# A change to a kernel

A Trainium2 kernel in Tile for eight cores. Each change is traced through the code before it is run; then its result is given, and at the end why.

## The kernel

This version passes the check below.

~~~python
from concourse import mybir
from concourse.libnrt import logical_to_physical_core_id, PhysicalAddress
from concourse.replica_groups import get_dma_mask_from_physical
N_CORES = 8
BF = mybir.dt.bfloat16
F32 = mybir.dt.float32
ACT = mybir.ActivationFunctionType
ALU = mybir.AluOpType
EPS = 1e-5
NG = 4
PADW = 272
TAPS = 17
ZW = 32
W8 = ("core_a", "core_b", "hbm")
def input_shard_spec():
    return {"x": (W8, None, None), "adj": (W8, None, None)}
class Plan:
    LAT = {("V", "V"): 127, ("A", "A"): 200, ("P", "P"): 0, ("A", "V"): 152}
    BANKS = 7
    def __init__(self, free):
        self.free = dict(free)
        self.ops = []
        self.maker = {}
        self.given = {}
    def value(self, name, t):
        self.given[name] = t
    def op(self, makes, needs, fn, new=(), uses=(), tail=0, **cost):
        o = dict(makes=makes, needs=needs, fn=fn, new=new, uses=tuple(uses) + tuple(new),
                 tail=tail, cost=cost, n=len(self.ops))
        self.ops.append(o)
        assert makes not in self.maker
        self.maker[makes] = o
    def lat(self, a, b):
        return self.LAT.get((a, b), 190)
    def run(self):
        ops = self.ops
        users, bank_ops = {}, {}
        for o in ops:
            for v in o["needs"]:
                if v in self.maker:
                    users.setdefault(v, []).append(o)
                else:
                    assert v in self.given, v
            for b in o["uses"]:
                bank_ops.setdefault(b, []).append(o)
        def urgency(o):
            if "u" not in o:
                nxt = max((urgency(k) + 170 for k in users.get(o["makes"], ())), default=0)
                o["u"] = max(nxt, o["tail"]) + min(o["cost"].values())
            return o["u"]
        for o in ops:
            urgency(o)
        free = dict(self.free)
        banks = [0] * self.BANKS
        held = {}
        done = {}
        todo = list(ops)
        order = []
        while todo:
            best = None
            cand = []
            for o in todo:
                if any(v in self.maker and v not in done for v in o["needs"]):
                    continue
                if len(o["new"]) > len(banks):
                    continue
                for e in o["cost"]:
                    t = free[e]
                    for v in o["needs"]:
                        if v in done:
                            d, de = done[v]
                            t = max(t, d + self.lat(de, e))
                        else:
                            t = max(t, self.given[v])
                    if o["new"]:
                        t = max(t, sorted(banks)[len(o["new"]) - 1])
                    cand.append((t, e, o))
            assert cand, ("stuck", [o["makes"] for o in todo][:20], list(held))
            t0 = min(c[0] for c in cand)
            first = [c for c in cand if c[0] <= t0 + 60]
            eng = min(first, key=lambda c: c[0])[1]
            here = [c for c in cand if c[1] == eng]
            t1 = min(c[0] for c in here)
            t, e, o = max((c for c in here if c[0] <= t1 + 40), key=lambda c: (c[2]["u"], -c[2]["n"]))
            if len(o["cost"]) > 1:
                t, e, o = min((c for c in cand if c[2] is o), key=lambda c: c[0] + o["cost"][c[1]])
            end = t + o["cost"][e]
            free[e] = end
            done[o["makes"]] = (end, e)
            o["end"] = end
            o["on"] = e
            todo.remove(o)
            order.append((t, len(order), o, e))
            banks.sort()
            for b in o["new"]:
                banks.pop(0)
                held[b] = True
            for b in o["uses"]:
                if all("end" in k for k in bank_ops[b]):
                    banks.append(max(k["end"] + self.lat(k["on"], "P") for k in bank_ops[b]))
                    del held[b]
        order.sort(key=lambda c: (c[0], c[1]))
        return order
def kernel(tc, ins, outs):
    nc = tc.nc
    out = outs[0]
    x, adj = ins["x"], ins["adj"]
    PE, A, V, G, S = nc.tensor, nc.scalar, nc.vector, nc.gpsimd, nc.sync
    def inp(name):
        return ins["L0_gnn_" + name]
    def col(ap, t=None):
        if t is None:
            return ap[:].rearrange("(p o) -> p o", o=1)
        return ap[:].rearrange("(t p) -> p t", p=128)
    with (
        tc.sbuf_pool(name="const", bufs=1) as const,
        tc.psum_pool(name="psum", bufs=8) as psum,
        tc.manual_schedule(),
    ):
        def sb(shape, name, dt=BF):
            return const.tile(shape, dt, name=name)
        def bank(shape, dt=F32):
            return psum.tile(shape, dt, name="bank", tag="bank")
        ident = sb([128, 128], "ident")
        e0 = sb([128, 128], "e0")
        warm = sb([128, 128], "warm")
        x_nat = sb([128, NG, 2, 128], "x_nat")
        adj_nat = sb([128, NG, 2, 256], "adj_nat")
        w2n = sb([128, 128, TAPS], "w2n")
        w2t = sb([128, TAPS, 128], "w2t")
        wc1 = sb([128, 128], "wc1")
        wmg = sb([128, 128], "wmg")
        wse = sb([3, 128], "wse")
        wc1t = sb([128, 128], "wc1t")
        wmgt = sb([128, 128], "wmgt")
        wset = sb([128, 2, 3], "wset")
        wih = sb([128, 3, 256], "wih")
        whh = sb([128, 3, 128], "whh")
        wiht = sb([128, 6, 128], "wiht")
        whht = sb([128, 3, 128], "whht")
        bn = [sb([128, 4], "bnp%d" % i) for i in range(2)]
        rsd = [sb([128, 1], "rsd%d" % i, F32) for i in range(2)]
        bsc = [sb([128, 1], "bsc%d" % i, F32) for i in range(2)]
        bsh = [sb([128, 1], "bsh%d" % i, F32) for i in range(2)]
        bih = sb([128, 3], "bih")
        bhh = sb([128, 3], "bhh")
        brz = sb([128, 2], "brz", F32)
        bhn = sb([128, 1], "bhn", F32)
        bnn = sb([128, 1], "bnn", F32)
        bms = sb([128, 131], "bms")
        junk = sb([1, 8], "junk", F32)
        eps = sb([128, 1], "eps", F32)
        h0 = sb([128, NG, PADW], "h0")
        h1 = sb([128, NG, PADW], "h1")
        hn = sb([128, NG, 2, 128], "hn")
        Z = [sb([128, 2, 3 * ZW], "Z%d" % i) for i in range(2)]
        sp = [sb([128, 2, 2, 3], "sp%d" % i, F32) for i in range(2)]
        sq = [sb([128, 2, 2], "sq%d" % i, F32) for i in range(2)]
        za = [sb([128, 256], "za%d" % i) for i in range(NG)]
        zb = [sb([128, 256], "zb%d" % i) for i in range(2)]
        recv = sb([128, N_CORES, NG, 256], "recv")
        ob = sb([128, NG, 2, 128], "ob")
        def xh(g0):
            return x[g0:g0 + 2].rearrange("g (p c) d -> p g c d", c=2)
        def ah(g0):
            return adj[g0:g0 + 2].rearrange("g (p c) m -> p g c m", c=2)
        V.memset(junk[:], 0.0)
        A.activation(junk[:], junk[:], ACT.Sqrt)
        S.dma_start(x_nat[:, 0:2], xh(0))
        S.dma_start(w2n[:, 0:64], inp("conv2_w")[:, 0:64])
        S.dma_start(wc1[:], inp("conv1_w")[:].rearrange("o i k -> o (i k)"))
        S.dma_start(w2n[:, 64:128], inp("conv2_w")[:, 64:128])
        S.dma_start(bn[0][:, 1:2], col(inp("bn1_g")))
        S.dma_start(wmg[:], inp("w_msg")[:])
        S.dma_start(wse[:], inp("w_se")[:])
        S.dma_start(x_nat[:, 2:4], xh(2))
        S.dma_start(adj_nat[:, 0:2], ah(0))
        S.dma_start(wih[:], inp("w_ih")[:].rearrange("(t p) i -> p t i", p=128))
        S.dma_start(whh[:], inp("w_hh")[:].rearrange("(t p) i -> p t i", p=128))
        S.dma_start(adj_nat[:, 2:4], ah(2))
        V.memset(warm[:], 0.0)
        V.memset(eps[:], EPS)
        V.memset(ident[:], 1.0)
        V.memset(e0[:], 0.0)
        V.memset(e0[0:1, :], 1.0)
        V.memset(bms[:], 0.0)
        for t in (h0, h1):
            V.memset(t[:, :, 0:8], 0.0)
            V.memset(t[:, :, 264:272], 0.0)
        zv = [z[:].rearrange("p c (g k) -> p c g k", k=ZW)[:, :, 0:2] for z in Z]
        for hf in range(2):
            V.memset(Z[hf][:], 0.0)
            V.memset(zv[hf][:, :, :, 18:20], -1.0)
        for t in za + zb:
            V.memset(t[:], 0.0)
        for k, nm in ((0, "v"), (2, "m"), (3, "b")):
            G.dma_start(bn[0][:, k:k + 1], col(inp("bn1_" + nm)))
        G.affine_select(
            out=ident[:], in_=ident[:], pattern=[[-1, 128]], compare_op=ALU.is_equal,
            fill=0.0, base=0, channel_multiplier=1,
        )
        G.dma_start(bms[0:1, 128:131], inp("b_se")[:].rearrange("(o d) -> o d", o=1))
        G.dma_start(bms[0:1, 0:128], inp("b_msg")[:].rearrange("(o d) -> o d", o=1))
        for k, nm in enumerate("vgmb"):
            G.dma_start(bn[1][:, k:k + 1], col(inp("bn2_" + nm)))
        G.dma_start(bih[:], col(inp("b_ih"), 3))
        G.dma_start(bhh[:], col(inp("b_hh"), 3))
        wps = bank([128, 512])
        warm_out = wps[:].rearrange("p (a b) -> p a b", a=4)
        wr = warm[:].unsqueeze(1).to_broadcast([128, 4, 128])
        for _ in range(7):
            PE.matmul(warm_out, warm[:], wr, start=True, stop=True)
        G.tensor_scalar(whh[:, 2], whh[:, 2], 0.5, None, ALU.mult)
        G.tensor_tensor(brz[:], bih[:, 0:2], bhh[:, 0:2], ALU.add)
        G.tensor_scalar(brz[:], brz[:], 0.5, None, ALU.mult)
        G.tensor_scalar(bhn[:], bhh[:, 2:3], 0.5, None, ALU.mult)
        G.tensor_copy(bnn[:], bih[:, 2:3])
        plan = Plan({"P": 12130, "A": 10300, "V": 10350, "G": 18300})
        op = plan.op
        for v, t in (("warm", 10000), ("x0", 11100), ("x1", 11100), ("x2", 13750), ("x3", 13750), ("adj0", 14560), ("adj1", 14560),
                     ("adj2", 16580), ("adj3", 16580), ("wc1", 12200), ("wmg", 13370), ("wse", 13370), ("w2n", 13070),
                     ("bn1", 13200), ("bn1v", 12500), ("bn2", 16900), ("bse", 13370), ("bmsg", 13760),
                     ("wih", 15160), ("whh", 15760), ("gb", 18300)):
            plan.value(v, t)
        B = {}
        copy = {"V": V.tensor_copy, "A": A.copy}
        def chunk(t, c, pad=0):
            return t[:, pad:pad + 256].rearrange("d (p c) -> d c p", c=2)[:, c]
        st = [sb([128, 2, 6], "st%d" % i, F32) for i in range(NG)]
        mv = [sb([128, 2, 2], "mv%d" % i, F32) for i in range(NG)]
        sd = [sb([128, 2], "sd%d" % i, F32) for i in range(NG)]
        rs = [sb([128, 2], "rs%d" % i, F32) for i in range(NG)]
        def layer_norm(g):
            def stats(e, c):
                V.bn_stats(st[g][:, c], x_nat[:, g, c])
            def aggr(e):
                for c in range(2):
                    V.bn_aggr(mv[g][:, c], st[g][:, c])
            def root(e):
                A.activation(sd[g][:], mv[g][:, :, 1], ACT.Sqrt, bias=eps[:])
            def inv(e):
                V.reciprocal(rs[g][:], sd[g][:])
            def norm(e, c):
                V.tensor_scalar(hn[:, g, c], x_nat[:, g, c], mv[g][:, c, 0:1],
                                rs[g][:, c:c + 1], ALU.subtract, ALU.mult)
            def tr(e):
                B["h%d" % g] = bank([128, 2, 128], BF)
                for c in range(2):
                    PE.transpose(B["h%d" % g][:, c], hn[:, g, c], ident[:])
            def relu(e):
                A.activation(h0[:, g, 8:264].rearrange("d (p c) -> d c p", c=2), B["h%d" % g][:], ACT.Relu)
            k = "%d" % g
            for c in range(2):
                op("st%d" % c + k, ["x" + k], lambda e, c=c: stats(e, c), V=202)
            op("mv" + k, ["st0" + k, "st1" + k], aggr, V=200)
            op("sd" + k, ["mv" + k], root, A=190)
            op("rs" + k, ["sd" + k], inv, V=82)
            for c in range(2):
                op("hn%d" % c + k, ["rs" + k], lambda e, c=c: norm(e, c), V=223)
            op("ht" + k, ["hn0" + k, "hn1" + k], tr, new=["h" + k], P=132 if g > 1 else 214)
            op("h0" + k, ["ht" + k], relu, uses=["h" + k], A=264)
        bsd = [sb([128, 1], "bsd%d" % i, F32) for i in range(2)]
        def batch_norm(i, need_v, need):
            def root(e):
                A.activation(bsd[i][:], bn[i][:, 0:1], ACT.Sqrt, bias=eps[:])
            def scale(e):
                V.reciprocal(rsd[i][:], bsd[i][:])
                V.tensor_tensor(bsc[i][:], rsd[i][:], bn[i][:, 1:2], ALU.mult)
            tmp = sb([128, 1], "bnt%d" % i, F32)
            def shift(e):
                V.tensor_tensor(tmp[:], bsc[i][:], bn[i][:, 2:3], ALU.mult)
            def shift2(e):
                V.tensor_tensor(bsh[i][:], bn[i][:, 3:4], tmp[:], ALU.subtract)
            k = "%d" % i
            op("bsd" + k, [need_v], root, A=188)
            op("bsc" + k, ["bsd" + k, need], scale, V=270)
            op("bnt" + k, ["bsc" + k, need], shift, V=69)
            op("bsh" + k, ["bnt" + k], shift2, V=69)
        def small_weights():
            def tr0(e):
                B["wc1"] = bank([128, 128], BF)
                PE.transpose(B["wc1"][:], wc1[:], ident[:])
            def tr1(e):
                B["ws"] = bank([128, 2, 128], BF)
                PE.transpose(B["ws"][:, 0], wmg[:], ident[:])
                PE.transpose(B["ws"][:, 1, 0:4][:, 0:3], wse[:], ident[0:3, 0:3])
            def put_se(e):
                for j in range(2):
                    copy[e](wset[:, j], B["ws"][:, 1, 0:3])
            op("wc1T", ["wc1"], tr0, new=["wc1"], P=107)
            op("wc1t", ["wc1T"], lambda e: copy[e](wc1t[:], B["wc1"][:]), uses=["wc1"], V=131, A=158)
            op("wsT", ["wmg", "wse"], tr1, new=["ws"], P=150)
            op("wset", ["wsT"], put_se, uses=["ws"], V=132, A=110)
            op("wmgt", ["wsT"], lambda e: copy[e](wmgt[:], B["ws"][:, 0]), uses=["ws"], V=131, A=158)
        def w2_block(j, k0, k1):
            b = "w2%d" % j
            def tr(e):
                B[b] = bank([128, 8, 128], BF)
                for k in range(k0, k1):
                    PE.transpose(B[b][:, k - k0], w2n[:, :, k], ident[:])
            op(b + "T", ["w2n"], tr, new=[b], P=62 * (k1 - k0))
            op(b, [b + "T"], lambda e: copy[e](w2t[:, k0:k1], B[b][:, 0:k1 - k0]), uses=[b],
               V=70 + 67 * (k1 - k0), A=50 + 107 * (k1 - k0))
        def gru_weights():
            def tr0(e):
                B["wih"] = bank([128, 8, 128], BF)
                for t in range(3):
                    for b in range(2):
                        PE.transpose(B["wih"][:, 2 * t + b], wih[:, t, b * 128:b * 128 + 128], ident[:])
            def tr1(e):
                B["whh"] = bank([128, 8, 128], BF)
                for t in range(3):
                    PE.transpose(B["whh"][:, t], whh[:, t], ident[:])
            op("wihT", ["wih"], tr0, new=["wih"], P=400)
            op("wiht", ["wihT"], lambda e: copy[e](wiht[:], B["wih"][:, 0:6]), uses=["wih"], V=465, A=691)
            op("whhT", ["whh"], tr1, new=["whh"], P=200)
            op("whht", ["whhT"], lambda e: copy[e](whht[:], B["whh"][:, 0:3]), uses=["whh"], V=265, A=370)
        def conv1(g):
            k = "%d" % g
            def mm(e):
                B["c1" + k] = bank([128, 256])
                PE.matmul(B["c1" + k][:], wc1t[:], h0[:, g, 8:264], start=True, stop=True)
            def put(e):
                A.activation(h1[:, g, 8:264], B["c1" + k][:], ACT.Relu, bias=bsh[0][:], scale=bsc[0][:])
            op("c1" + k, ["h0" + k, "wc1t"], mm, new=["c1" + k], P=131)
            op("h1" + k, ["c1" + k, "bsh0", "bsc0"], put, uses=["c1" + k], A=451)
        xt = sb([128, NG, 256], "xt")
        xc = sb([128, NG, 256], "xc")
        SPLIT = ((0, 3), (3, 6), (6, 9), (9, 12), (12, 15), (15, 17))
        def conv2(g):
            k = "%d" % g
            def mm(e, k0, k1):
                if k0 == 0:
                    B["c2" + k] = bank([128, 256])
                for t in range(k0, k1):
                    PE.matmul(B["c2" + k][:], w2t[:, t], h1[:, g, t:t + 256], start=t == 0, stop=t == TAPS - 1)
            def add(e):
                V.scalar_tensor_tensor(xt[:, g], B["c2" + k][:], bsc[1][:], h0[:, g, 8:264], ALU.mult, ALU.add)
            def relu(e):
                V.tensor_scalar(xc[:, g], xt[:, g], bsh[1][:], 0.0, ALU.add, ALU.max)
            prev = "h1" + k
            for i, (k0, k1) in enumerate(SPLIT):
                me = "c2%d_%d" % (g, i)
                op(me, [prev, "w2%d" % (k0 // 6)], lambda e, k0=k0, k1=k1: mm(e, k0, k1),
                   new=["c2" + k] if i == 0 else [], uses=[] if i == 0 else ["c2" + k], P=131 * (k1 - k0))
                prev = me
            op("xt" + k, [prev, "bsc1"], add, uses=["c2" + k], V=396)
            op("xc" + k, ["xt" + k, "bsh1"], relu, V=196)
        msg = sb([128, NG, 2, 128], "msg")
        ex = sb([128, NG, 2, 256], "ex")
        am = sb([128, NG, 2, 256], "am")
        xn = sb([128, NG, 256], "xn")
        def masks(g):
            k = "%d" % g
            def tr(e):
                if g % 2 == 0:
                    B["mk%d" % (g // 2)] = bank([128, 2, 2, 2, 128], BF)
                a = adj_nat[:, g].rearrange("p c (q k) -> p c k q", k=2)
                for mc in range(2):
                    for c in range(2):
                        PE.transpose(B["mk%d" % (g // 2)][:, g % 2, mc, c], a[:, c, mc], ident[:])
            b = ["mk%d" % (g // 2)]
            op("mk" + k, ["adj" + k] + (["mk%d" % (g - 1)] if g % 2 else []), tr,
               new=[] if g % 2 else b, uses=b if g % 2 else [], P=430 if g < 2 else 264)
        def messages(hf):
            k = "%d" % hf
            def mm(e):
                ps = B["ms" + k] = bank([128, 2, 2, 128])
                for g in range(2):
                    for c in range(2):
                        PE.matmul(ps[:, g, c], chunk(h0[:, 2 * hf + g], c, 8), wmgt[:], start=g + c == 0, stop=False)
                PE.matmul(ps[:].rearrange("p g c d -> p (g c) d"), e0[:],
                          bms[:, 0:128].unsqueeze(1).to_broadcast([128, 4, 128]), start=False, stop=True)
            op("ms" + k, ["h0%d" % (2 * hf), "h0%d" % (2 * hf + 1), "wmgt", "bmsg"], mm, new=["ms" + k], P=528)
            op("msg" + k, ["ms" + k], lambda e: A.activation(msg[:, 2 * hf:2 * hf + 2], B["ms" + k][:], ACT.Relu),
               uses=["ms" + k], A=478)
        def structure(hf):
            k = "%d" % hf
            z = zv[hf]
            def mm(e):
                ps = B["s" + k] = bank([128, 2, 2, 2, 3])
                for c in range(2):
                    for g in range(2):
                        PE.matmul(ps[:, c, g], chunk(h0[:, 2 * hf + g], c, 8), wset[:], start=g + c == 0, stop=False)
                PE.matmul(ps[:].rearrange("p c g s r -> p (c g s) r"), e0[:],
                          bms[:, 128:131].unsqueeze(1).to_broadcast([128, 8, 3]), start=False, stop=True)
            def s6(n):
                return B["s" + k][:].rearrange("p c g s r -> p c g (s r)")[:, :, :, 0:n]
            def hi(e):
                V.tensor_copy(z[:, :, :, 3:9], s6(6))
            def square(e):
                A.activation(sp[hf][:], s6(3), ACT.Square, scale=0.5 ** 0.5)
            def lo(e):
                V.tensor_tensor(z[:, :, :, 0:3], s6(3), z[:, :, :, 3:6], ALU.subtract)
                V.tensor_tensor(z[:, :, :, 9:12], s6(3), z[:, :, :, 3:6], ALU.subtract)
            def norms(e):
                V.tensor_reduce(sq[hf][:], sp[hf][:], mybir.AxisListType.X, ALU.add)
            def qhi(e):
                V.tensor_copy(z[:, :, :, 15], sq[hf][:])
                V.tensor_copy(z[:, :, :, 21], sq[hf][:])
            def qlo(e):
                V.tensor_tensor(z[:, :, :, 16], sq[hf][:], z[:, :, :, 15], ALU.subtract)
                V.tensor_tensor(z[:, :, :, 22], sq[hf][:], z[:, :, :, 15], ALU.subtract)
            def tr(e):
                zp = B["z" + k] = bank([64, 2, 2, 128], BF)
                for w in range(2):
                    for c in range(2):
                        PE.transpose(zp[:, w, c], Z[hf][:, c, 3 * w:3 * w + 64], ident[:])
            def put(i):
                def fn(e):
                    zp = B["z" + k][:].rearrange("k w c p -> k w (c p)")
                    r = slice(32 * i, 32 * i + 32) if i < 2 else slice(0, 64)
                    copy[e]((za[2 * hf + i] if i < 2 else zb[hf])[r, :], zp[r, i // 2])
                return fn
            b = ["s" + k]
            op("s" + k, ["h0%d" % (2 * hf), "h0%d" % (2 * hf + 1), "wset", "bse"], mm, new=b, P=130)
            op("sp" + k, ["s" + k], square, uses=b, A=61)
            op("zh" + k, ["s" + k, "sp" + k], hi, uses=b, V=90)
            op("zn" + k, ["sp" + k], norms, V=81)
            op("zl" + k, ["zh" + k, "zn" + k], lo, uses=b, V=162)
            op("zq" + k, ["zn" + k, "zl" + k], qhi, V=142)
            op("zr" + k, ["zq" + k], qlo, V=146)
            op("zT" + k, ["zr" + k, "zl" + k], tr, new=["z" + k], P=264)
            for i, nm in enumerate(("za%d" % (2 * hf), "za%d" % (2 * hf + 1), "zb" + k)):
                op(nm, ["zT" + k], put(i), uses=["z" + k], V=200, A=264)
        def attend(g):
            k = "%d" % g
            hf = g // 2
            def dist(e):
                ps = B["d" + k] = bank([128, 2, 256])
                for mc in range(2):
                    PE.matmul(ps[:, mc], za[g][:, mc * 128:mc * 128 + 128], zb[hf][:], start=True, stop=True)
            def expo(e):
                A.activation(ex[:, g], B["d" + k][:], ACT.Exp, scale=2.0)
            def mul(e):
                V.tensor_tensor(am[:, g], ex[:, g],
                                B["mk%d" % hf][:, g % 2].rearrange("m a c p -> m a (c p)"), ALU.mult)
            def nmp(e):
                ps = B["n" + k] = bank([128, 256])
                for mc in range(2):
                    PE.matmul(ps[:], msg[:, g, mc], am[:, g, mc], start=mc == 0, stop=mc == 1)
            def put(e):
                copy[e](xn[:, g].rearrange("d (p c) -> d c p", c=2), B["n" + k][:].rearrange("d (c p) -> d c p", c=2))
            op("d" + k, ["za" + k, "zb%d" % hf], dist, new=["d" + k], P=262)
            op("ex" + k, ["d" + k, "table"], expo, uses=["d" + k], A=478)
            op("am" + k, ["ex" + k, "mk" + k], mul, uses=["mk%d" % hf], V=335)
            op("nm" + k, ["am" + k, "msg%d" % hf], nmp, new=["n" + k], P=262)
            op("xn" + k, ["nm" + k], put, uses=["n" + k], A=264, V=335)
        def gru(g, tail):
            k = "%d" % g
            hh, xn_, xc_ = h0[:, g, 8:264], xn[:, g], xc[:, g]
            last = g == NG - 1
            gh, tr, tz, q, a_, nn, om, zc, zh, e_, f = (
                sb([128, 256], nm + k) for nm in ("gh", "tr", "tz", "q", "a", "nn", "om", "zc", "zh", "e", "f"))
            def hidden(e):
                B["p" + k] = bank([128, 256])
                PE.matmul(B["p" + k][:], whht[:, 2], hh, start=True, stop=True)
            def gate(t, part):
                def fn(e):
                    b = "g%d%s" % (t, k)
                    if part == 0:
                        B[b] = bank([128, 256])
                        if t < 2:
                            PE.matmul(B[b][:], whht[:, t], hh, start=True, stop=False)
                        PE.matmul(B[b][:], wiht[:, 2 * t + 1], xn_, start=t == 2, stop=False)
                    else:
                        PE.matmul(B[b][:], wiht[:, 2 * t], xc_, start=False, stop=t < 2 or not last)
                return fn
            def put_gh(e):
                if e == "A":
                    A.activation(gh[:], B["p" + k][:], ACT.Identity, bias=bhn[:])
                else:
                    V.tensor_scalar(gh[:], B["p" + k][:], bhn[:], None, ALU.add)
            def tanh(dst, b, bias, scale):
                return lambda e: A.activation(dst[:], B[b + k][:], ACT.Tanh, bias=bias, scale=scale)
            op("p" + k, ["h0" + k, "whht"], hidden, new=["p" + k], P=131)
            op("gh" + k, ["p" + k, "gb"], put_gh, uses=["p" + k], A=358, V=396)
            for t in (0, 2, 1):
                b = "g%d%s" % (t, k)
                op("pre" + b, ["h0" + k, "whht", "wiht", "xn" + k], gate(t, 0), new=[b], P=131 if t == 2 else 262)
                op(b, ["pre" + b, "xc" + k], gate(t, 1), uses=[b], P=131)
            op("tr" + k, ["g0" + k, "gb", "table"], tanh(tr, "g0", brz[:, 0:1], 0.5), uses=["g0" + k], A=358)
            op("tz" + k, ["g1" + k, "gb", "table"], tanh(tz, "g1", brz[:, 1:2], 0.5), uses=["g1" + k], A=358)
            op("q" + k, ["tr" + k, "gh" + k],
               lambda e: V.scalar_tensor_tensor(q[:], tr[:], 1.0, gh[:], ALU.add, ALU.mult), V=335)
            if last:
                op("a" + k, ["q" + k, "g2" + k],
                   lambda e: PE.matmul(B["g2" + k][:], ident[:], q[:], start=False, stop=True), uses=["g2" + k], P=131)
                op("nn" + k, ["a" + k], lambda e: A.activation(nn[:], B["g2" + k][:], ACT.Tanh, bias=bnn[:]),
                   uses=["g2" + k], A=358)
            else:
                op("a" + k, ["q" + k, "g2" + k],
                   lambda e: V.tensor_tensor(a_[:], B["g2" + k][:], q[:], ALU.add), uses=["g2" + k], V=335)
                op("nn" + k, ["a" + k], lambda e: A.activation(nn[:], a_[:], ACT.Tanh, bias=bnn[:]), A=400)
            op("om" + k, ["tz" + k], lambda e: V.tensor_scalar(om[:], tz[:], -0.5, 0.5, ALU.mult, ALU.add), V=135)
            op("zc" + k, ["tz" + k], lambda e: V.tensor_scalar(zc[:], tz[:], 0.5, 0.5, ALU.mult, ALU.add), V=135)
            op("hz" + k, ["zc" + k], lambda e: V.tensor_tensor(zh[:], zc[:], hh, ALU.mult), V=202)
            op("e" + k, ["nn" + k, "om" + k], lambda e: V.tensor_tensor(e_[:], om[:], nn[:], ALU.mult), V=202)
            def out_tr(e):
                B["o" + k] = bank([128, 2, 128], BF)
                for c in range(2):
                    PE.transpose(B["o" + k][:, c], chunk(f, c), ident[:])
            def out_mm(src, first):
                def fn(e):
                    if first:
                        B["o" + k] = bank([128, 2, 128])
                    for c in range(2):
                        PE.matmul(B["o" + k][:, c], chunk(src, c), ident[:],
                                  start=first and c == 0, stop=not first and c == 1)
                return fn
            def put(e):
                V.tensor_tensor(ob[:, g], B["o" + k][:], x_nat[:, g], ALU.add)
            if last:
                op("oz" + k, ["hz" + k], out_mm(zh, True), new=["o" + k], P=132)
                op("o" + k, ["e" + k, "oz" + k], out_mm(e_, False), uses=["o" + k], P=132)
            else:
                op("f" + k, ["e" + k, "hz" + k], lambda e: V.tensor_tensor(f[:], e_[:], zh[:], ALU.add), V=202)
                op("o" + k, ["f" + k], out_tr, new=["o" + k], P=132)
            op("ob" + k, ["o" + k], put, uses=["o" + k], tail=tail, V=335 if last else 202)
        for i in range(10):
            op("warm%d" % i, ["warm"], lambda e: PE.matmul(wps[:, 0:128], warm[:], warm[:], start=True, stop=True), P=107)
        for g in range(NG):
            layer_norm(g)
            masks(g)
        batch_norm(0, "bn1v", "bn1")
        batch_norm(1, "bn2", "bn2")
        small_weights()
        for j, (k0, k1) in enumerate(((0, 6), (6, 12), (12, 17))):
            w2_block(j, k0, k1)
        gru_weights()
        op("table", ["sd2", "sd3", "bsd1"], lambda e: A.activation(junk[:], junk[:], ACT.Tanh), A=1383)
        for g in range(NG):
            conv1(g)
            conv2(g)
            attend(g)
            gru(g, 5300 + 2000 * (NG - 1 - g))
        for hf in range(2):
            messages(hf)
            structure(hf)
        order = plan.run()
        with tc.collective(replica_groups=[list(range(N_CORES))], shared_outs=[recv[:]], sems=7) as cc:
            sems = list(cc.sems)
            sent = sems.pop()
            def exchange(i, gs):
                groups = [(1, 8)] if i < 3 else [(1, 4), (4, 6), (6, 8)]
                ss = [sems.pop(0) for _ in groups]
                for arm in tc.SwitchCoreId([mybir.EngineType.Pool, mybir.EngineType.SP]):
                    rank = arm.logical % N_CORES
                    base = arm.logical - rank
                    def phys(r):
                        return logical_to_physical_core_id(base + r, arm.node_id_4)
                    def mask(r):
                        return get_dma_mask_from_physical(phys(r), phys(0))
                    if rank:
                        to = PhysicalAddress.from_phys(phys(0), node_id=arm.node_id_4)
                        assert to.rid == arm.pa.rid
                        sem = next(s for s, (a, b) in zip(ss, groups) if a <= rank < b)
                        cc.remote_dma(
                            recv[:, rank, gs], ob[:, gs].rearrange("p g c d -> p g (c d)"),
                            remote_sem=sem, local_sem=sent,
                            pid=to.pnc, routing_id=to.rid, dma_engine_mask=mask(rank),
                        )
                        if i == NG - 1:
                            cc.wait_inc(sent, NG * bin(mask(rank)).count("1"), acquire_for_writing=[ob[:]],
                                        block_collective=True)
                    else:
                        o = out[:].rearrange("(r g) (p c) d -> g p r (c d)", g=NG, c=2)
                        for g in range(gs.start, gs.stop):
                            nc.sync.dma_start(o[g][:, 0], ob[:, g].rearrange("p c d -> p (c d)"))
                        cc.wait_entry_barrier(synchronizes=[recv[:, :, gs]])
                        for s, (a, b) in zip(ss, groups):
                            total = sum(bin(mask(r)).count("1") for r in range(a, b))
                            cc.wait_inc(s, total, acquire=[recv[:, a:b, gs]])
                        for a, b in groups:
                            for g in range(gs.start, gs.stop):
                                nc.sync.dma_start(o[g][:, a:b], recv[:, a:b, g])
            for t, _, o, e in order:
                o["fn"](e)
                if o["makes"][:2] == "ob":
                    g = int(o["makes"][2:])
                    exchange(g, slice(g, g + 1))
~~~

## The check

Each version is built for the chip and then run in the instruction-level simulator with its race detector on. The run must end, and the outputs must be finite and agree with the reference within bounds. A version can fail by a data race, a semaphore race, a deadlock, NaN or inf, wrong values, a read of memory that it has not written, or a refusal by the build. The simulator fills memory that was never written with NaN and refuses most reads of bytes that still belong to an earlier tile. Tile gives a tile its slot at its first write; tiles of one tag take their slots in the order in which the code first writes them, while other ready work may be reordered; a deadlock over slots is found when the kernel is built.

## Change 1, to the kernel above

~~~diff
--- before.py
+++ after.py
@@ -144,12 +144,12 @@
         bsh = [sb([128, 1], "bsh%d" % i, F32) for i in range(2)]
         bih = sb([128, 3], "bih")
         bhh = sb([128, 3], "bhh")
+        brz2 = sb([128, 2], "brz2", F32)
         brz = sb([128, 2], "brz", F32)
         bhn = sb([128, 1], "bhn", F32)
         bnn = sb([128, 1], "bnn", F32)
         bms = sb([128, 131], "bms")
         junk = sb([1, 8], "junk", F32)
-        eps = sb([128, 1], "eps", F32)
         h0 = sb([128, NG, PADW], "h0")
         h1 = sb([128, NG, PADW], "h1")
         hn = sb([128, NG, 2, 128], "hn")
@@ -165,7 +165,7 @@
         def ah(g0):
             return adj[g0:g0 + 2].rearrange("g (p c) m -> p g c m", c=2)
         V.memset(junk[:], 0.0)
-        A.activation(junk[:], junk[:], ACT.Sqrt)
+        A.activation(junk[:], junk[:], ACT.Exp)
         S.dma_start(x_nat[:, 0:2], xh(0))
         S.dma_start(w2n[:, 0:64], inp("conv2_w")[:, 0:64])
         S.dma_start(wc1[:], inp("conv1_w")[:].rearrange("o i k -> o (i k)"))
@@ -178,8 +178,11 @@
         S.dma_start(wih[:], inp("w_ih")[:].rearrange("(t p) i -> p t i", p=128))
         S.dma_start(whh[:], inp("w_hh")[:].rearrange("(t p) i -> p t i", p=128))
         S.dma_start(adj_nat[:, 2:4], ah(2))
+        for k, nm in enumerate("vgmb"):
+            S.dma_start(bn[1][:, k:k + 1], col(inp("bn2_" + nm)))
+        S.dma_start(bih[:], col(inp("b_ih"), 3))
+        S.dma_start(bhh[:], col(inp("b_hh"), 3))
         V.memset(warm[:], 0.0)
-        V.memset(eps[:], EPS)
         V.memset(ident[:], 1.0)
         V.memset(e0[:], 0.0)
         V.memset(e0[0:1, :], 1.0)
@@ -201,48 +204,37 @@
         )
         G.dma_start(bms[0:1, 128:131], inp("b_se")[:].rearrange("(o d) -> o d", o=1))
         G.dma_start(bms[0:1, 0:128], inp("b_msg")[:].rearrange("(o d) -> o d", o=1))
-        for k, nm in enumerate("vgmb"):
-            G.dma_start(bn[1][:, k:k + 1], col(inp("bn2_" + nm)))
-        G.dma_start(bih[:], col(inp("b_ih"), 3))
-        G.dma_start(bhh[:], col(inp("b_hh"), 3))
         wps = bank([128, 512])
         warm_out = wps[:].rearrange("p (a b) -> p a b", a=4)
         wr = warm[:].unsqueeze(1).to_broadcast([128, 4, 128])
         for _ in range(7):
             PE.matmul(warm_out, warm[:], wr, start=True, stop=True)
-        G.tensor_scalar(whh[:, 2], whh[:, 2], 0.5, None, ALU.mult)
-        G.tensor_tensor(brz[:], bih[:, 0:2], bhh[:, 0:2], ALU.add)
-        G.tensor_scalar(brz[:], brz[:], 0.5, None, ALU.mult)
-        G.tensor_scalar(bhn[:], bhh[:, 2:3], 0.5, None, ALU.mult)
-        G.tensor_copy(bnn[:], bih[:, 2:3])
-        plan = Plan({"P": 12130, "A": 10300, "V": 10350, "G": 18300})
+        plan = Plan({"P": 12130, "A": 10300, "V": 10350, "G": 12100})
         op = plan.op
         for v, t in (("warm", 10000), ("x0", 11100), ("x1", 11100), ("x2", 13750), ("x3", 13750), ("adj0", 14560), ("adj1", 14560),
                      ("adj2", 16580), ("adj3", 16580), ("wc1", 12200), ("wmg", 13370), ("wse", 13370), ("w2n", 13070),
                      ("bn1", 13200), ("bn1v", 12500), ("bn2", 16900), ("bse", 13370), ("bmsg", 13760),
-                     ("wih", 15160), ("whh", 15760), ("gb", 18300)):
+                     ("wih", 15160), ("whh", 15760), ("bih", 17000), ("bhh", 17200)):
             plan.value(v, t)
         B = {}
         copy = {"V": V.tensor_copy, "A": A.copy}
         def chunk(t, c, pad=0):
             return t[:, pad:pad + 256].rearrange("d (p c) -> d c p", c=2)[:, c]
         st = [sb([128, 2, 6], "st%d" % i, F32) for i in range(NG)]
-        mv = [sb([128, 2, 2], "mv%d" % i, F32) for i in range(NG)]
-        sd = [sb([128, 2], "sd%d" % i, F32) for i in range(NG)]
-        rs = [sb([128, 2], "rs%d" % i, F32) for i in range(NG)]
+        mv2 = [sb([128, 2, 2, 2], "mv%d" % i, F32) for i in range(2)]
+        mv = [mv2[i // 2][:, i % 2] for i in range(NG)]
+        rs2 = [sb([128, 2, 2], "rs%d" % i, F32) for i in range(2)]
         def layer_norm(g):
             def stats(e, c):
                 V.bn_stats(st[g][:, c], x_nat[:, g, c])
             def aggr(e):
                 for c in range(2):
                     V.bn_aggr(mv[g][:, c], st[g][:, c])
-            def root(e):
-                A.activation(sd[g][:], mv[g][:, :, 1], ACT.Sqrt, bias=eps[:])
             def inv(e):
-                V.reciprocal(rs[g][:], sd[g][:])
+                G.tensor_scalar(rs2[g // 2][:], mv2[g // 2][:, :, :, 1], EPS, -0.5, ALU.add, ALU.pow)
             def norm(e, c):
                 V.tensor_scalar(hn[:, g, c], x_nat[:, g, c], mv[g][:, c, 0:1],
-                                rs[g][:, c:c + 1], ALU.subtract, ALU.mult)
+                                rs2[g // 2][:, g % 2, c:c + 1], ALU.subtract, ALU.mult)
             def tr(e):
                 B["h%d" % g] = bank([128, 2, 128], BF)
                 for c in range(2):
@@ -253,18 +245,16 @@
             for c in range(2):
                 op("st%d" % c + k, ["x" + k], lambda e, c=c: stats(e, c), V=202)
             op("mv" + k, ["st0" + k, "st1" + k], aggr, V=200)
-            op("sd" + k, ["mv" + k], root, A=190)
-            op("rs" + k, ["sd" + k], inv, V=82)
+            if g % 2:
+                op("rs%d" % (g // 2), ["mv%d" % (g - 1), "mv" + k], inv, G=180)
             for c in range(2):
-                op("hn%d" % c + k, ["rs" + k], lambda e, c=c: norm(e, c), V=223)
+                op("hn%d" % c + k, ["rs%d" % (g // 2)], lambda e, c=c: norm(e, c), V=223)
             op("ht" + k, ["hn0" + k, "hn1" + k], tr, new=["h" + k], P=132 if g > 1 else 214)
             op("h0" + k, ["ht" + k], relu, uses=["h" + k], A=264)
-        bsd = [sb([128, 1], "bsd%d" % i, F32) for i in range(2)]
         def batch_norm(i, need_v, need):
             def root(e):
-                A.activation(bsd[i][:], bn[i][:, 0:1], ACT.Sqrt, bias=eps[:])
+                G.tensor_scalar(rsd[i][:], bn[i][:, 0:1], EPS, -0.5, ALU.add, ALU.pow)
             def scale(e):
-                V.reciprocal(rsd[i][:], bsd[i][:])
                 V.tensor_tensor(bsc[i][:], rsd[i][:], bn[i][:, 1:2], ALU.mult)
             tmp = sb([128, 1], "bnt%d" % i, F32)
             def shift(e):
@@ -272,8 +262,8 @@
             def shift2(e):
                 V.tensor_tensor(bsh[i][:], bn[i][:, 3:4], tmp[:], ALU.subtract)
             k = "%d" % i
-            op("bsd" + k, [need_v], root, A=188)
-            op("bsc" + k, ["bsd" + k, need], scale, V=270)
+            op("rsd" + k, [need_v], root, G=175)
+            op("bsc" + k, ["rsd" + k, need], scale, V=69)
             op("bnt" + k, ["bsc" + k, need], shift, V=69)
             op("bsh" + k, ["bnt" + k], shift2, V=69)
         def small_weights():
@@ -313,7 +303,7 @@
                     PE.transpose(B["whh"][:, t], whh[:, t], ident[:])
             op("wihT", ["wih"], tr0, new=["wih"], P=400)
             op("wiht", ["wihT"], lambda e: copy[e](wiht[:], B["wih"][:, 0:6]), uses=["wih"], V=465, A=691)
-            op("whhT", ["whh"], tr1, new=["whh"], P=200)
+            op("whhT", ["whhn"], tr1, new=["whh"], P=200)
             op("whht", ["whhT"], lambda e: copy[e](whht[:], B["whh"][:, 0:3]), uses=["whh"], V=265, A=370)
         def conv1(g):
             k = "%d" % g
@@ -340,9 +330,10 @@
                 V.tensor_scalar(xc[:, g], xt[:, g], bsh[1][:], 0.0, ALU.add, ALU.max)
             prev = "h1" + k
             for i, (k0, k1) in enumerate(SPLIT):
+                first = 40000 if g + i == 0 else 0
                 me = "c2%d_%d" % (g, i)
                 op(me, [prev, "w2%d" % (k0 // 6)], lambda e, k0=k0, k1=k1: mm(e, k0, k1),
-                   new=["c2" + k] if i == 0 else [], uses=[] if i == 0 else ["c2" + k], P=131 * (k1 - k0))
+                   new=["c2" + k] if i == 0 else [], tail=first, uses=[] if i == 0 else ["c2" + k], P=131 * (k1 - k0))
                 prev = me
             op("xt" + k, [prev, "bsc1"], add, uses=["c2" + k], V=396)
             op("xc" + k, ["xt" + k, "bsh1"], relu, V=196)
@@ -442,7 +433,7 @@
             def put(e):
                 copy[e](xn[:, g].rearrange("d (p c) -> d c p", c=2), B["n" + k][:].rearrange("d (c p) -> d c p", c=2))
             op("d" + k, ["za" + k, "zb%d" % hf], dist, new=["d" + k], P=262)
-            op("ex" + k, ["d" + k, "table"], expo, uses=["d" + k], A=478)
+            op("ex" + k, ["d" + k], expo, uses=["d" + k], A=478)
             op("am" + k, ["ex" + k, "mk" + k], mul, uses=["mk%d" % hf], V=335)
             op("nm" + k, ["am" + k, "msg%d" % hf], nmp, new=["n" + k], P=262)
             op("xn" + k, ["nm" + k], put, uses=["n" + k], A=264, V=335)
@@ -474,24 +465,24 @@
             def tanh(dst, b, bias, scale):
                 return lambda e: A.activation(dst[:], B[b + k][:], ACT.Tanh, bias=bias, scale=scale)
             op("p" + k, ["h0" + k, "whht"], hidden, new=["p" + k], P=131)
-            op("gh" + k, ["p" + k, "gb"], put_gh, uses=["p" + k], A=358, V=396)
+            op("gh" + k, ["p" + k, "bhn"], put_gh, uses=["p" + k], A=358, V=396)
             for t in (0, 2, 1):
                 b = "g%d%s" % (t, k)
                 op("pre" + b, ["h0" + k, "whht", "wiht", "xn" + k], gate(t, 0), new=[b], P=131 if t == 2 else 262)
                 op(b, ["pre" + b, "xc" + k], gate(t, 1), uses=[b], P=131)
-            op("tr" + k, ["g0" + k, "gb", "table"], tanh(tr, "g0", brz[:, 0:1], 0.5), uses=["g0" + k], A=358)
-            op("tz" + k, ["g1" + k, "gb", "table"], tanh(tz, "g1", brz[:, 1:2], 0.5), uses=["g1" + k], A=358)
+            op("tr" + k, ["g0" + k, "brz"], tanh(tr, "g0", brz[:, 0:1], 0.5), uses=["g0" + k], A=358)
+            op("tz" + k, ["g1" + k, "brz"], tanh(tz, "g1", brz[:, 1:2], 0.5), uses=["g1" + k], A=358)
             op("q" + k, ["tr" + k, "gh" + k],
                lambda e: V.scalar_tensor_tensor(q[:], tr[:], 1.0, gh[:], ALU.add, ALU.mult), V=335)
             if last:
                 op("a" + k, ["q" + k, "g2" + k],
                    lambda e: PE.matmul(B["g2" + k][:], ident[:], q[:], start=False, stop=True), uses=["g2" + k], P=131)
-                op("nn" + k, ["a" + k], lambda e: A.activation(nn[:], B["g2" + k][:], ACT.Tanh, bias=bnn[:]),
+                op("nn" + k, ["a" + k, "bnn"], lambda e: A.activation(nn[:], B["g2" + k][:], ACT.Tanh, bias=bnn[:]),
                    uses=["g2" + k], A=358)
             else:
                 op("a" + k, ["q" + k, "g2" + k],
                    lambda e: V.tensor_tensor(a_[:], B["g2" + k][:], q[:], ALU.add), uses=["g2" + k], V=335)
-                op("nn" + k, ["a" + k], lambda e: A.activation(nn[:], a_[:], ACT.Tanh, bias=bnn[:]), A=400)
+                op("nn" + k, ["a" + k, "bnn"], lambda e: A.activation(nn[:], a_[:], ACT.Tanh, bias=bnn[:]), A=400)
             op("om" + k, ["tz" + k], lambda e: V.tensor_scalar(om[:], tz[:], -0.5, 0.5, ALU.mult, ALU.add), V=135)
             op("zc" + k, ["tz" + k], lambda e: V.tensor_scalar(zc[:], tz[:], 0.5, 0.5, ALU.mult, ALU.add), V=135)
             op("hz" + k, ["zc" + k], lambda e: V.tensor_tensor(zh[:], zc[:], hh, ALU.mult), V=202)
@@ -517,6 +508,11 @@
                 op("f" + k, ["e" + k, "hz" + k], lambda e: V.tensor_tensor(f[:], e_[:], zh[:], ALU.add), V=202)
                 op("o" + k, ["f" + k], out_tr, new=["o" + k], P=132)
             op("ob" + k, ["o" + k], put, uses=["o" + k], tail=tail, V=335 if last else 202)
+        op("whhn", ["whh"], lambda e: G.tensor_scalar(whh[:, 2], whh[:, 2], 0.5, None, ALU.mult), G=492)
+        op("bhn", ["bhh"], lambda e: G.tensor_scalar(bhn[:], bhh[:, 2:3], 0.5, None, ALU.mult), G=175)
+        op("bnn", ["bih"], lambda e: G.tensor_copy(bnn[:], bih[:, 2:3]), G=130)
+        op("brz2", ["bih", "bhh"], lambda e: G.tensor_tensor(brz2[:], bih[:, 0:2], bhh[:, 0:2], ALU.add), G=144)
+        op("brz", ["brz2"], lambda e: G.tensor_scalar(brz[:], brz2[:], 0.5, None, ALU.mult), G=177)
         for i in range(10):
             op("warm%d" % i, ["warm"], lambda e: PE.matmul(wps[:, 0:128], warm[:], warm[:], start=True, stop=True), P=107)
         for g in range(NG):
@@ -528,7 +524,6 @@
         for j, (k0, k1) in enumerate(((0, 6), (6, 12), (12, 17))):
             w2_block(j, k0, k1)
         gru_weights()
-        op("table", ["sd2", "sd3", "bsd1"], lambda e: A.activation(junk[:], junk[:], ACT.Tanh), A=1383)
         for g in range(NG):
             conv1(g)
             conv2(g)
~~~

### Trace

1. The hunks in order.
   - Tiles: `brz2` [128,2] F32 is added and `eps` [128,1] F32 is removed.
   - The first activation on `junk` becomes Exp.
   - Six DMAs (four columns of `bn[1]`, then `bih` and `bhh`) move from the G queue to S, and the `eps` memset goes.
   - Five G operations on `whh`, `brz`, `bhn` and `bnn` leave the straight code; `Plan` gets G=12100, and `gb` is split into `bih` and `bhh`.
   - `mv` becomes views of `mv2` [128,2,2,2]; `rs` becomes `rs2` [128,2,2], one per pair; `sd` goes.
   - `inv` and the batch-norm `root` become G `tensor_scalar` with ADD and POW; `bsd` goes.
   - `whhT` needs `whhn`, and the first segment of conv2(0) gets `tail=40000`.
   - `table` leaves the needs of `ex`, `tr` and `tz`, and its operation is removed.
   - `gh`, `tr`, `tz` and `nn` need `bhn`, `brz` and `bnn`.
   - Five G plan operations are added.

2. Does a use of a removed tile or name remain? `eps` was read only by the two `root` bodies and written by its memset; all three are gone. `sd` and `bsd` were written by `root`, read by `inv` and the reciprocal in `scale`, and named in the needs of `rs`, `bsc` and `table`; none survives. `gb` stood in `gh`, `tr` and `tz`, and all are rewritten. `table` stood in `ex`, `tr` and `tz`, also rewritten. The assertion `assert v in self.given, v` therefore has nothing to catch: `bih` and `bhh` are given, while `whhn`, `bhn`, `bnn`, `brz2` and `brz` are made by operations. The names `rs0`, `rs1`, `rsd0` and `rsd1` collide with no other `makes`.

3. Shapes of the paired norm. For g=0, `mv[0]` is `mv2[0][:, 0]`, shape [128,2,2], and `V.bn_aggr(mv[g][:, c], st[g][:, c])` writes [128,2] as before. For g=1 the view is `mv2[0][:, 1]`; for g=3 it is `mv2[1][:, 1]`. `inv` reads `mv2[g // 2][:, :, :, 1]`, the variances, as [128,2,2] with element steps 4 and 2, and writes `rs2` [128,2,2]. The index order is (graph, chunk) on both sides. `norm` takes `rs2[g // 2][:, g % 2, c:c + 1]` and `mv[g][:, c, 0:1]`, both [128,1] F32, so the two pointer scalars share a dtype as the Vector engine page of the Trainium skill requires.

4. Could `inv` be emitted before both halves of the variance exist? It is registered only when `g % 2`, with `["mv%d" % (g - 1), "mv" + k]`: for g=1 mv0 and mv1, for g=3 mv2 and mv3. `hn00` needs `rs0`, registered after it in code, but `run` resolves names through `self.maker` only after all registrations. Emission is sorted by start time, and a consumer starts at the producer's end plus a latency, later than its start because every cost is positive. Each writer is therefore emitted before its readers, and Tile adds the waits.

5. Is the G operation legal? Inputs are SBUF tiles (`mv2` F32, `bn` BF), outputs SBUF F32; no PSUM is touched. The Trainium skill does not say whether GpSimd takes POW. The immediates EPS and -0.5 give (v+1e-5)^-0.5, the same number as reciprocal of sqrt. A variance is nonnegative, so the base is positive for layer norm; the batch-norm running variance went under Sqrt before with the same eps, so no new domain appears. The opcode remains the one unconfirmed operand.

6. Batch norm. `rsd` is written on G, then `V.tensor_tensor(bsc[i][:], rsd[i][:], bn[i][:, 1:2], ALU.mult)` reads it; `bsc` needs `rsd` and `need`. For i=0 all four `bn[0]` columns are loaded in straight code earlier; for i=1 the four S DMAs precede the plan. No column lacks a writer.

7. Moved DMAs. HWDGE cannot cast, so a dtype difference between DRAM and the BF tiles would be refused. `bn[0][:, 1:2]` from `bn1_g`, and `wih` and `whh`, already load on S into BF tiles in the passing code. That shows the weights and one norm vector are two-byte, though the dtype of `b_ih`, `b_hh` and the other norm vectors is not printed. `bih[:]` from `(t p) -> p t` is 384 runs of one element, far below 65,535 per engine. The destinations are fresh tiles, so no earlier access to them has to be waited for.

8. The five gate operations. `whhn` scales `whh[:, 2]` in place on G and `whhT` needs `whhn`; no other operation reads `whh`. `brz2` reads both biases, then `brz` reads `brz2` and both tanh calls need `brz`. `bhn` is read by `put_gh`, and `bnn` by both forms of `nn`; both are in the needs. The Pool instructions `brz2` and `brz` use the same partitions, so the same core writes and reads each value, and Tile tracks the dependency as well.

9. Activation table. The first Exp runs on `junk`, which was memset to zero, giving 1.0, never read by output code. Exp, Tanh and Relu are listed together in `exp_and_others`; should Square need another set, the compiler places a load before it. Removing the preload costs time at most.

10. PSUM slots: does the new ordering deadlock? `wps` takes one of eight, and the plan manages seven. An operation with `new` starts no earlier than a bank's free time, which is the end of its last user plus a latency, so in emission order every user precedes the new first write. Only the assertion `stuck` could fail. Holders that wait on another bank are mk0, mk1 and the three `pre` gates of a graph with `xn` but no `xc`. Two such graphs plus mk1 would hold seven and starve a conv2. `tail=40000` lifts c20_0 and everything before it, so conv2(0) gets its bank early. For later graphs the c2 chain has six segments (17 taps, 131 each) before `xc`, giving it higher urgency than its own graph's `pre` gates. The exact schedule cannot be run on paper; no starving state follows from the lines.

11. Accumulation and bank sharing. Reordering could interleave groups, but each accumulation group owns its tile. The exception is shared banks such as mk0, written by g=0 then g=1 transposes, where `mk1` needs `mk0` and nothing accumulates. A and V reads of `ws` or `z` in one bank are serialised by Tile. Conv2 segments remain chained by `prev`, with start at t=0 and stop at t=16.

12. Space: `eps`, `sd` and `bsd` leave and `brz2` arrives; `mv2` and `rs2` hold the same elements as before, so there is no growth to add up. The output exchange is untouched: `o["makes"][:2] == "ob"` still matches only the four `ob` operations, so seven semaphores still serve 1+1+1+3 plus `sent`, with one spare.

13. Weighing. No race, missing writer or wrong value follows. The remaining doubts are a build refusal over POW on GpSimd or over a casting DMA on S, and a stuck plan. The riskiest new access is the paired read of `mv2` on G, closed by the needs `["mv%d" % (g - 1), "mv" + k]`. The forecast is a pass.

Verdict before the run: it passes the check (chance of passing: 86 in 100).

### Result

The version was refused by the build.

~~~text
AssertionError: tensor_scalar on nc.gpsimd: op0=add and op1=pow must each be one of bypass, add, subtract, mult, max, min, is_equal, is_gt, is_ge, is_le, is_lt, the Pool engine's TENSOR_SCALAR op set (neuron-cc: NCC_IXCG966 "Instruction engine check failed (Pool)"; a bit-vector op pair is a Vector-engine-only form there, NCC_IBIR766). not_equal and the bit-vector ops run on nc.vector.tensor_scalar; divide, pow, mod and abs_max on neither engine's tensor_scalar
~~~

## Trying a fix

The message refuses op1=pow in a `tensor_scalar` on `nc.gpsimd`: the Pool set has add but no pow, and pow is on neither engine's `tensor_scalar`. The change set this off in `inv`, which computes `rs2` from `mv2` with `EPS, -0.5, ALU.add, ALU.pow`, and repeated it in the batch-norm `root`, which writes `rsd`. Step 5 left the opcode unconfirmed. Moving either line to Vector would not help. A repair has to supply one over the root of variance plus eps from accepted instructions: Sqrt with the `eps` bias on Scalar, then `V.reciprocal`, as the passing kernel has it. The pairing in `rs2`, the moved DMAs and the planned Pool operations can stay. Both pow lines are mended, and the `eps` tile and its memset return because the bias reads them.

~~~diff
--- before.py
+++ after.py
@@ -151,4 +151,5 @@
         bms = sb([128, 131], "bms")
         junk = sb([1, 8], "junk", F32)
+        eps = sb([128, 1], "eps", F32)
         h0 = sb([128, NG, PADW], "h0")
         h1 = sb([128, NG, PADW], "h1")
@@ -184,4 +185,5 @@
         S.dma_start(bhh[:], col(inp("b_hh"), 3))
         V.memset(warm[:], 0.0)
+        V.memset(eps[:], EPS)
         V.memset(ident[:], 1.0)
         V.memset(e0[:], 0.0)
@@ -231,6 +233,8 @@
                 for c in range(2):
                     V.bn_aggr(mv[g][:, c], st[g][:, c])
+            def root(e):
+                A.activation(rs2[g // 2][:], mv2[g // 2][:, :, :, 1], ACT.Sqrt, bias=eps[:])
             def inv(e):
-                G.tensor_scalar(rs2[g // 2][:], mv2[g // 2][:, :, :, 1], EPS, -0.5, ALU.add, ALU.pow)
+                V.reciprocal(rs2[g // 2][:], rs2[g // 2][:])
             def norm(e, c):
                 V.tensor_scalar(hn[:, g, c], x_nat[:, g, c], mv[g][:, c, 0:1],
@@ -247,5 +251,6 @@
             op("mv" + k, ["st0" + k, "st1" + k], aggr, V=200)
             if g % 2:
-                op("rs%d" % (g // 2), ["mv%d" % (g - 1), "mv" + k], inv, G=180)
+                op("sd%d" % (g // 2), ["mv%d" % (g - 1), "mv" + k], root, A=190)
+                op("rs%d" % (g // 2), ["sd%d" % (g // 2)], inv, V=82)
             for c in range(2):
                 op("hn%d" % c + k, ["rs%d" % (g // 2)], lambda e, c=c: norm(e, c), V=223)
@@ -254,6 +259,7 @@
         def batch_norm(i, need_v, need):
             def root(e):
-                G.tensor_scalar(rsd[i][:], bn[i][:, 0:1], EPS, -0.5, ALU.add, ALU.pow)
+                A.activation(rsd[i][:], bn[i][:, 0:1], ACT.Sqrt, bias=eps[:])
             def scale(e):
+                V.reciprocal(rsd[i][:], rsd[i][:])
                 V.tensor_tensor(bsc[i][:], rsd[i][:], bn[i][:, 1:2], ALU.mult)
             tmp = sb([128, 1], "bnt%d" % i, F32)
@@ -263,6 +269,6 @@
                 V.tensor_tensor(bsh[i][:], bn[i][:, 3:4], tmp[:], ALU.subtract)
             k = "%d" % i
-            op("rsd" + k, [need_v], root, G=175)
-            op("bsc" + k, ["rsd" + k, need], scale, V=69)
+            op("rsd" + k, [need_v], root, A=188)
+            op("bsc" + k, ["rsd" + k, need], scale, V=270)
             op("bnt" + k, ["bsc" + k, need], shift, V=69)
             op("bsh" + k, ["bnt" + k], shift2, V=69)
~~~

No pow remains, and Sqrt with an `eps` bias and the reciprocal are forms the first kernel already ran. The roots are inverted in place over identical elements, and the plan needs order writer before reader. Space grows by one [128, 1] F32 tile. The build stopped before the six moved DMAs, the new Pool operations and perhaps the bank schedule were proved, so a cast refusal or a `stuck` plan may still show; both look unlikely. Chance of passing: 84 in 100.

The patched version passed the check.

The run confirms that no second refusal, race or wrong value lay behind the pow lines; the patched version was not run on a chip. The patch cures the fault. It gives up taking Sqrt off Scalar, while the Exp preload and the removal of `table` stay. "The build stopped before the six moved DMAs" misleads: their calls and `plan.run()` precede the two pow calls. The patched costs still meant a fresh schedule, which passed.

## Why change 1 failed

The deciding rule comes from the message: both operations of a Pool `tensor_scalar` must be in that engine's fixed list. The message does not say whether `inv` or `root` was traced first, and either alone is enough. Before the change, Scalar took the root with ACT.Sqrt and Vector the reciprocal, so neither line put an ALU operation outside the list on Pool.

On a chip. The build refuses this version, so no program exists and nothing reaches a chip.

The trace in hindsight. Step 5 asked the right question, but what it settled, the memories of the operands, the arithmetic of the immediates and the sign of the base, does not bear on whether Pool takes the opcode. The printed code offered a signal. Every Pool `tensor_scalar` of the passing kernel uses `ALU.mult`, and no instruction there on any engine uses `ALU.pow`, so the passing run vouched for nothing about it. The list itself stands only in the message.

Step 13 named a refusal over POW as a doubt, yet called the paired read of `mv2` the riskiest access and forecast a pass. A needs list orders that read and says nothing about the opcode. In the patched version the same paired read, now on Scalar, passed.

Step 12 miscounts: `exchange` takes 1+1+1+3 = 6 semaphores and `sent` is one more, so all seven are used and none is spare.

Step 10's list of holders that wait on another bank is incomplete. A `c2` tile is held from its first segment on, while the segment that starts at tap 6 needs `w21`, whose transposes take a bank of their own. The omission did not decide the result: `inv` and `root` run only after `plan.run()` has returned, so the plan was not stuck.

To carry over. When a change moves arithmetic to another engine with an ALU operation that the passing kernel never uses, check that operation against what that engine's form of the instruction accepts before weighing order or shapes; `tensor_scalar` refuses pow on Pool and on Vector alike, while the Sqrt activation followed by a reciprocal is a form that the passing kernel vouches for.
